# A change to a kernel

A Trainium2 kernel in raw Bass. Each change is traced through the code before it is run; then its result is given, and at the end why.

## The inputs

From the reference program:

~~~python
kernel_name = 'mk_sandwich_d1_jaxref_r4_07a4d1'
_drawn_inputs = setup_inputs
def setup_inputs(seed: int=0):
    np.random.seed(seed)
    _w = jnp.asarray
    def _L0_attn_setup():
        import jax, jax.numpy as jnp
        import numpy as np
        from jax import lax
        BLOCK_LEN = 128
        NEG_INF = -1000000000.0
        key = jax.random.key(seed)
        ks = jax.random.split(key, 8)
        N, L, Dm = (2, 2048, 1024)
        W, H, dh = (256, 16, 64)
        s = lambda fan: 1.0 / np.sqrt(fan)
        return {'inputs': jax.random.normal(ks[0], (N, L, Dm), jnp.float32), 'conv_w': jax.random.normal(ks[1], (3, Dm, 3 * W), jnp.float32) * s(3 * Dm), 'conv_b': jnp.zeros((3 * W,), jnp.float32), 'wq': jax.random.normal(ks[2], (W, H, dh), jnp.float32) * s(W), 'bq': jnp.zeros((H, dh), jnp.float32), 'wk': jax.random.normal(ks[3], (W, H, dh), jnp.float32) * s(W), 'bk': jnp.zeros((H, dh), jnp.float32), 'wv': jax.random.normal(ks[4], (W, H, dh), jnp.float32) * s(W), 'bv': jnp.zeros((H, dh), jnp.float32), 'wo': jax.random.normal(ks[5], (H, dh, W), jnp.float32) * s(H * dh), 'bo': jnp.zeros((W,), jnp.float32), 'proj_w': jax.random.normal(ks[6], (W, Dm), jnp.float32) * s(W), 'proj_b': jnp.zeros((Dm,), jnp.float32)}
    _L0_attn_in = _L0_attn_setup()
    def _L0_ffn_setup():
        import jax, jax.numpy as jnp
        import numpy as np
        LORA_R = 16
        SCALE = 16.0 / np.sqrt(16.0)
        NUM_EXPERTS = 4
        TOP_K = 2
        IN_F = 1024
        OUT_F = 1024
        key = jax.random.key(seed)
        k_x, k_a, k_b, k_r = jax.random.split(key, 4)
        x = jax.random.normal(k_x, (2, 512, IN_F), dtype=jnp.float32)
        A = jax.random.normal(k_a, (NUM_EXPERTS, LORA_R, IN_F), dtype=jnp.float32) * (1.0 / np.sqrt(IN_F))
        B = jax.random.normal(k_b, (NUM_EXPERTS, OUT_F, LORA_R), dtype=jnp.float32) * 0.02
        Wr = jax.random.normal(k_r, (NUM_EXPERTS, IN_F), dtype=jnp.float32) * 0.02
        return {'x': x, 'A': A, 'B': B, 'Wr': Wr}
    _L0_ffn_in = _L0_ffn_setup()
    _d = {'L0_attn_inputs': _L0_attn_in['inputs'], 'L0_attn_conv_w': _L0_attn_in['conv_w'], 'L0_attn_conv_b': _L0_attn_in['conv_b'], 'L0_attn_wq': _L0_attn_in['wq'], 'L0_attn_bq': _L0_attn_in['bq'], 'L0_attn_wk': _L0_attn_in['wk'], 'L0_attn_bk': _L0_attn_in['bk'], 'L0_attn_wv': _L0_attn_in['wv'], 'L0_attn_bv': _L0_attn_in['bv'], 'L0_attn_wo': _L0_attn_in['wo'], 'L0_attn_bo': _L0_attn_in['bo'], 'L0_attn_proj_w': _L0_attn_in['proj_w'], 'L0_attn_proj_b': _L0_attn_in['proj_b'], 'L0_ffn_A': _L0_ffn_in['A'], 'L0_ffn_B': _L0_ffn_in['B'], 'L0_ffn_Wr': _L0_ffn_in['Wr']}
    _x0 = _d['L0_attn_inputs']
    _d['L0_attn_inputs'] = jax.random.normal(jax.random.fold_in(jax.random.key(seed), 1), (4, 512, 1024), dtype=_x0.dtype)
    del _x0
    return _d
def setup_inputs(seed=0):
    import zlib
    import numpy as np
    out = dict(_drawn_inputs(seed))
    spreads = {'L0_attn_conv_b': (0.0, 0.1),
     'L0_attn_bq': (0.0, 0.1),
     'L0_attn_bk': (0.0, 0.1),
     'L0_attn_bv': (0.0, 0.1),
     'L0_attn_bo': (0.0, 0.1),
     'L0_attn_proj_b': (0.0, 0.1)}
    factors = {}
    for name, (base, spread) in spreads.items():
        noise = np.random.default_rng([zlib.crc32(name.encode()), seed]).standard_normal(out[name].shape)
        drawn = base * np.exp(spread * noise) if base else spread * noise
        out[name] = jnp.asarray(drawn.astype(out[name].dtype))
    for name, factor in factors.items():
        out[name] = (out[name] * factor).astype(out[name].dtype)
    return out
~~~

## The kernel

This version passes the check below. Parts that the changes do not touch are left out, as marked.

~~~python
import concourse.bass as bass
from concourse import mybir
from contextlib import ExitStack
F32 = mybir.dt.float32
I32 = mybir.dt.int32
F32R = mybir.dt.float32r
ALU = mybir.AluOpType
ACT = mybir.ActivationFunctionType
AX = mybir.AxisListType
P = 128
NB, L, D = 4, 512, 1024
TB = L // P
KD = D // P
W = 256
KW = W // P
NC = 3 * KW
# ... lines 17 to 22 left out
HP = H // 2
E, R = 4, 16
ER = E * R
# ... lines 26 to 32 left out
CHUNK = 512
HALF = CHUNK // P
HALVES = KD // HALF
SLOTS = FILT * HALVES
ALL = NC * SLOTS
RAW_SLOTS, SPLIT_SLOTS = 4, 7
SUM_LEAD = 1
SUMS = 3
# ... lines 41 to 46 stand in the diff
    (16, "lora_turn", 1), (17, "x1_stats", 1, 1), (18, "x1_stats", 2, 1), (18, "lora_mid", 1), (18, "lora_turn", 2),
    (19, "x1_stats", 3, 1), (20, "norm3", 0, TB), (20, "lora_mid", 2), (20, "lora_turn", 3), (21, "mid_out", 0), (21, "mid_out", 1),
    (22, "lora_mid", 3), (23, "mid_out", 2), (23, "mid_out", 3), (24, "gates", 0, TB), (27, "turn_mid", 0, TB),
    (28, "lora_out", 0, 2, ("side", "turn"), True), (30, "delta_keep", 0, 2), (31, "lora_out", 2, 2), (33, "norm4", 0, TB),
# ... lines 51 to 70 left out
def side(b):
# ... lines 72 to 102 left out
CHUNKS = chunk_names()
# ... lines 104 to 114 left out
LOADED = [k for k, name in enumerate(CHUNKS) if not is_summed(name) and not is_whole(k)]
KEPT = {}
# ... lines 117 to 119 left out
KEEP = list(KEPT.values())
KEPT_AT = {weights: i for i, weights in enumerate(KEPT)}
def low_on_dve(k):
# ... lines 123 to 125 left out
    _, b, c, j, half = name
    turn = C_ORDER.index(c)
    return turn * SLOTS + slot_order(b, turn).index((j, half)) in LOW_ON_DVE_FIRST
class Plan:
# ... lines 130 to 133 left out
        self.bank, self.drain = {}, {}
        self.kept = self.loaded = self.brought = self.split = self.added = 0
# ... lines 136 to 138 left out
    def put(self, *stage):
        self.stages.append(stage)
        self.known.add(stage)
    def at(self, name):
        return [s[1:] for s in self.stages if s[0] == name]
# ... lines 144 to 149 left out
        for _, step in due:
# ... lines 151 to 154 left out
    def take(self, use, kind, *freed):
        turns = self.turns[kind]
        n = len(turns)
        turns.append(freed)
        self.bank[use] = kind, n % 2, turns[n - 2] if n >= 2 else None
    def drained(self, use, kind):
        self.drain[use] = self.turns[kind][-2:]
    def load_chunks(self):
# ... lines 163 to 165 left out
        while self.loaded < len(LOADED):
# ... lines 167 to 170 left out
            if n >= RAW_SLOTS and CHUNKS[LOADED[n - RAW_SLOTS]][:2] == ("conv", 0):
                _, _, c, _, half = CHUNKS[LOADED[n - RAW_SLOTS]]
# ... lines 173 to 183 left out
    def split_chunks(self, upto):
        self.load_chunks()
        while self.added <= min(upto + SUM_LEAD, len(CHUNKS) - 1):
            if CHUNKS[self.added][:2] == ("conv", 0):
                self.put("sum", self.added)
            self.added += 1
        while self.split <= min(upto, len(CHUNKS) - 1):
            k = self.split
            if k >= SPLIT_SLOTS and ("used", k - SPLIT_SLOTS) not in self.known:
                break
            self.split += 1
            if not is_whole(k):
                self.put("split", k)
            self.load_chunks()
    def ahead(self, k):
        upto = k
        while upto + 1 < len(CHUNKS) and upto < k + {"conv": LEAD, "qk": QK_LEAD}.get(CHUNKS[upto + 1][0], SLOW_LEAD):
            upto += 1
        return upto
    def use_chunk(self, *name, over=True):
        k = NUMBER[name]
        if self.later_splits is None:
# ... lines 206 to 212 stand in the diff
            self.over.append((k,))
            self.known.add(("used", k))
    def std(self, norm, b, t0, n):
        self.put("std", norm, b, t0, n)
    def turn_x(self, b, kt):
        self.take(("turn_x", b, kt), "turn", "xt", b, kt)
# ... lines 219 to 223 left out
    def conv(self, b, turn, slot):
        c = C_ORDER[turn]
        if slot == 0 and turn == 1:
            self.drained(("conv", b), "stream")
# ... lines 228 to 235 left out
        for kt in range(KW):
# ... lines 237 to 253 left out
    def project_wo(self, b, h):
        if h == 0:
            self.drained(("project_wo", b), "side")
# ... lines 257 to 271 left out
        for half in range(2):
# ... lines 273 to 307 left out
    def make(self):
# ... lines 309 to 323 stand in the diff
                self.take(("mix_inner", kt), "stream", "inner_low", kt)
                put("mix_inner", kt)
                put("copy_x", 0, kt)
                put("inner_hi", kt)
                put("filter_outer", kt)
            if kt:
                put("x_hi", 0, kt - 1)
            if kt < KD:
                put("inner_lo", kt)
            if kt:
# ... lines 334 to 346 stand in the diff
            done = 0
            for t in range(TB):
                self.tick()
                self.project_v(b, 0, t)
                if t >= 2 and more:
                    put("x_stats", b + 1, 2 * t - 4)
                    put("x_stats", b + 1, 2 * t - 3)
# ... lines 354 to 420 left out
class Signal:
    def __init__(self, sem, events):
        self.sem, self.count, self.raised = sem, {e: i + 1 for i, e in enumerate(events)}, 0
    def __call__(self, *event):
        return self.sem, self.count[event]
    def __contains__(self, event):
        return event in self.count
    def now(self, *event):
        self.raised += 1
        assert self.count[event] == self.raised, event
        return self.sem, 1
# ... lines 432 to 441 left out
        self.engine, self.seen = engine, {}
    def wait_ge(self, sem, value):
        if self.seen.get(sem.name, 0) < value:
            self.engine.wait_ge(sem, value)
            self.seen[sem.name] = value
def build(nc, x, conv_w, wq, wk, wv, wo, proj_w, biases, proj_b, aw, b_t, out):
    with ExitStack() as ctx:
        def sb(name, shape, dt=F32):
            return ctx.enter_context(nc.sbuf_tensor(name, shape, dt))
        def sem(name):
            return ctx.enter_context(nc.semaphore(name))
        ident = sb("ident", [P, P])
        mask = sb("mask", [P, P])
        bias = sb("bias", [P, NC + 3 * HP + KW])
# ... lines 456 to 459 left out
        aw_sb = sb("aw_sb", [P, KD, ER + E])
# ... lines 461 to 483 left out
        work = [sb(f"work{t}", [P, D]) for t in range(TB)]
# ... lines 485 to 492 left out
        norms = {}
        for name in ("ln1", "ln2", "ln3", "ln4"):
            norms[name] = (sb(name + "_mv", [P, TB, 2]), sb(name + "_r", [P, TB]), sb(name + "_nmr", [P, TB]))
        stats = sb("stats", [P, TB, 2, nc.vector.BN_STATS_DIM])
# ... lines 497 to 500 left out
        before = sb("before", [P, TB, E, E])
        rank = sb("rank", [P, TB, E])
        gtop = sb("gtop", [P, TB])
# ... lines 504 to 509 stand in the diff
        aw_shift = sb("aw_shift", [P, TB, ER + E])
        mid2, mid_t = (tile[:, :].rearrange("p (t n) -> p t n", t=TB) for tile in (o_lo, o_hi))
        bank = [ctx.enter_context(nc.psum_tensor(f"bank{i}", [P, 512], F32)) for i in range(8)]
        score_banks, wo_banks = bank[2:4], bank[6:8]
        conv_banks = [bank[2:4], bank[0:2]]
        banks_of = {"stream": bank[0:2], "v": bank[2:4], "turn": bank[4:6], "side": bank[6:8]}
        kept_pairs = nc.dram_tensor("kept_pairs", (len(KEPT), P, 2, CHUNK), F32, kind="Internal").ap()
        plan = Plan()
        stages, at = plan.stages, plan.at
        mixes = conv_out[:, 0:P].rearrange("p (j n) -> p j n", j=2)
        def first_inner(kt):
            kind, i, _ = plan.bank["mix_inner", kt]
# ... lines 522 to 549 left out
        x3_turned = Signal(sem("x3_turned"), tiles_by_half("lora_turn"))
        mid_done = Signal(sem("mid_done"), at("lora_mid"))
# ... lines 552 to 558 stand in the diff
        split_high = Signal(sem("split_high"), at("split"))
        m12_out = Signal(sem("m12_out"), at("conv_out"))
# ... lines 561 to 565 left out
        po_high = Signal(sem("po_high"), [(b, m) for (b,) in at("finish_wo") for m in range(KW)])
# ... lines 567 to 572 left out
        stats_done = Signal(sem("stats_done"), [
            e for s in stages for e in {
                "x_stats": lambda b, t: [("ln1", b, t)],
                "proj_bias": lambda b, t, n: [("ln2", b, t, n)],
                "x1_stats": lambda b, t0, n: [("ln3", b, t) for t in range(t0, t0 + n)],
                "lora_out": lambda b, t0, n: [("ln4", b, t, j) for t in range(t0, t0 + n) for j in range(2)],
            }.get(s[0], lambda *a: [])(*s[1:])])
# ... lines 580 to 585 stand in the diff
        filters = [CHUNKS[k][2:] + (k,) for (k,) in at("sum")]
        outer_full = Signal(sem("outer_full"), [(c, half) for c, j, half, k in filters if j == 3])
        sum_full = Signal(sem("sum_full"), [(k,) for c, j, half, k in filters if j in (1, 2)])
        split_low_dve = Signal(sem("split_low_dve"), [(k,) for (k,) in at("split") if low_on_dve(k)])
# ... lines 590 to 599 left out
        po_low_done = Signal(sem("po_low_done"), [(b, m) for (b,) in at("finish_wo") for m in range(KW)])
        attn_out = Signal(sem("attn_out"), at("proj_bias"))
        aw_summed = Signal(sem("aw_summed"), at("aw_sum"))
# ... lines 603 to 617 left out
        filt_pool = Signal(sem("filt_pool"), at("filter_x"))
        x_scaled_pool = Signal(sem("x_scaled_pool"), [s for s in at("scale_x") if s[0] and s[1] < TB // 2])
        split_low_pool = Signal(sem("split_low_pool"), [(k,) for (k,) in at("split") if not low_on_dve(k)])
        m12_summed = Signal(sem("m12_summed"), [s + (i,) for s in at("conv_out") for i in range(2)])
        prob_full_pool = Signal(sem("prob_full_pool"), [s for s in at("normalise") if s[2] == 0])
        s_raw = [sem(f"s_raw{i}") for i in range(RAW_SLOTS)]
# ... lines 624 to 630 stand in the diff
        whole_full, pair_kept = Arrival(), Arrival()
        for stage, *a in stages:
            if stage == "bring":
                whole_full.expect(s_whole[a[0] % SPLIT_SLOTS], a[0])
            elif stage == "keep":
                pair_kept.expect(s_kept[a[0] % SPLIT_SLOTS], a[0])
            elif stage == "load":
                for _ in range(2 if CHUNKS[a[0]][0] == "qk" else 1):
                    raw_full.expect(s_raw[LOADED.index(a[0]) % RAW_SLOTS], a[0])
            elif stage == "load_tap1":
                for half in range(HALVES):
                    tap1_full.expect(s_tap1[C_ORDER.index(a[0]) % 2][half], a[0], half)
            elif stage == "load_x":
                work_full.expect(s_work[a[1]], "x", *a)
            elif stage == "load_residual":
                work_full.expect(s_work[a[1]], "residual", *a)
# ... lines 647 to 653 stand in the diff
        conv_done = lambda b, turn: chunk_used(NUMBER["conv", b, C_ORDER[turn], J_ORDER[-1], HALVES - 1])
        mid_place = lambda b, t: (*plan.bank["lora_mid", b, t - t % 2][:2], t % 2 * 256)
# ... lines 656 to 661 left out
        norm_done = lambda norm, b, t: next(std_done(*s[:3]) for s in at("std") if s[:2] == (norm, b) and s[2] <= t < s[2] + s[3])
# ... lines 663 to 668 left out
        def tensor_program(pe):
            w = Waits(pe)
            def take(use):
                kind, i, freed = plan.bank[use]
                if freed:
                    w.wait_ge(*bank_free(*freed))
                return banks_of[kind][i]
# ... lines 676 to 689 left out
                return pe.matmul(dst, w_l, m_h, start=False, stop=stop)
            def turn_x(b, kt):
# ... lines 692 to 698 stand in the diff
                dst = take(("mix_inner", kt)).rearrange("p (j n) -> p j n", j=2)
                for j in range(2):
                    w.wait_ge(*mix_steps(j, 2))
                n = P // 2
                for t in range(TB):
# ... lines 704 to 710 stand in the diff
                outer_bank, inner_bank, m2_bank, m3_bank = conv_places(b, turn)
                if slot == 0 and turn >= 2:
                    w.wait_ge(*conv_added(b, turn - 2))
                elif slot == 0 and turn == 1:
                    drained(("conv", b))
                elif slot == 0 and b:
# ... lines 717 to 720 left out
                for i in range(HALF):
                    kt = half * HALF + i
                    w.wait_ge(*f_low(b, kt))
                    cols = slice(i * P, (i + 1) * P)
# ... lines 725 to 741 left out
            def project_qk(b, h, j):
# ... lines 743 to 746 left out
                for kt in range(KW):
                    c = j * KW + kt
                    w.wait_ge(*c_low(b, c_turn(c)))
                    cols = slice(c * P, (c + 1) * P)
# ... lines 751 to 789 left out
            def project_wo(b, h):
# ... lines 791 to 794 left out
                for m in range(KW):
                    cols = slice(m * P, (m + 1) * P)
# ... lines 797 to 817 left out
            def lora_mid(b, t):
                if t % 2 == 0:
                    take(("lora_mid", b, t))
                kind, i, col = mid_place(b, t)
                acc = banks_of[kind][i][:, col:col + ER + E]
                for kt in range(KD):
                    w.wait_ge(*x3_t_full(b, t, kt // 4))
                    ins = pe.matmul(acc, x3_t[:, kt, :], aw_sb[:, kt, :], start=kt == 0, stop=kt == KD - 1)
# ... lines 826 to 832 stand in the diff
                ins.then_inc(*aw_sum_done.now())
            def turn_mid(b, t0, n):
                dst = take(("turn_mid", b, t0))
# ... lines 836 to 839 left out
            def lora_out(b, t0, n):
                w.wait_ge(*mid_ready(b, t0))
                w.wait_ge(*lora_low(1))
                for t in range(t0, t0 + n):
                    for j in range(2):
                        acc = take(("lora_out", b, t, j))
                        cols = slice(j * 512, (j + 1) * 512)
                        pe.matmul(acc[:, :], mid_t[:, t, :], lora_b[0][:, cols], start=True, stop=False)
                        pe.matmul(acc[:, :], mid_t[:, t, :], lora_b[1][:, cols], start=False, stop=True).then_inc(*delta.now(b, t, j))
# ... lines 849 to 856 left out
        def scalar_program(act):
            w = Waits(act)
            def scale_row(norm, b, t, dst, src):
# ... lines 860 to 870 stand in the diff
                    w.wait_ge(*outer_filtered(back(KD, b, kt, 2)[1]))
                elif b:
# ... lines 873 to 876 left out
                act.activation(xt[kt % 2][:, 1:L + 1], dst[:, :], ACT.Copy).then_inc(*xt_full.now(b, kt))
            def inner_hi(kt):
                w.wait_ge(*inner_mixed(kt))
                act.activation(f_hi[:, kt, 1:3, :], first_inner(kt), ACT.Copy).then_inc(*inner_high.now(kt))
            def x_hi(b, kt):
                if b == 0:
                    w.wait_ge(*outer_filtered(kt))
                    act.activation(f_hi[:, kt, 0:4:3, :], first_outer(kt), ACT.Copy).then_inc(*f_high.now(b, kt))
# ... lines 885 to 889 left out
                act.activation(f_hi[:, kt, :, :], filt[:, :, :], ACT.Copy).then_inc(*f_high.now(b, kt))
            def split(k):
# ... lines 892 to 897 left out
                act.activation(w_hi[k % SPLIT_SLOTS][:, 0:n], raw_of(k)[:, 0:n], ACT.Copy).then_inc(*split_high.now(k))
            def lora_weights():
                w.wait_ge(s_lora, 4 * 16)
                for i, src in enumerate(lora_raw):
                    act.activation(lora_b[0][:, i * 512:(i + 1) * 512], src[:, :], ACT.Copy).then_inc(*lora_high.now(i))
# ... lines 903 to 925 left out
            def project_v(b, n, t):
                kind, i, _ = plan.bank["project_v", b, n, t]
# ... lines 928 to 931 left out
            def turn_prob(b, h):
                for g in range(2):
                    kind, i, _ = plan.bank["turn_prob", b, h, g]
# ... lines 935 to 937 left out
                    act.activation(prob_t[:, g, :], banks_of[kind][i][:, :], ACT.Copy).then_inc(*prob_t_full.now(b, h, g))
            def exp(b, h, g, part):
                w.wait_ge(*ntop_done(b, h, g))
                for t in range(part * TB // 2, (part + 1) * TB // 2):
                    ins = act.activation(prob[:, g, t, :], prob[:, g, t, :], ACT.Exp, bias=ntop[:, g, t:t + 1], scale=QK_SCALE,
                                         accum_out=total[:, g, t:t + 1])
                if part:
                    ins.then_inc(*exp_done.now(b, h, g))
            def attend(b, h):
                kind, i, _ = plan.bank["attend", b, h]
# ... lines 948 to 950 left out
                act.activation(o_hi[:, :], banks_of[kind][i][:, :], ACT.Identity, bias=head_bias(2, h)).then_inc(*o_high.now(b, h))
            def finish_wo(b):
                for m in range(KW):
                    w.wait_ge(*wo_done(b, HP - 1))
                    act.activation(po_hi[:, m, :], wo_banks[m][:, :], ACT.Identity, bias=out_bias(m)).then_inc(*po_high.now(b, m))
            def lora_turn(b, t):
                for half in range(2):
                    kind, i, _ = plan.bank["lora_turn", b, t, half]
# ... lines 959 to 961 left out
                    act.activation(x3_t[:, half * 4:(half + 1) * 4, :], banks_of[kind][i][:, :].rearrange("p (k n) -> p k n", n=P),
                                   ACT.Copy).then_inc(*x3_t_full.now(b, t, half))
# ... lines 964 to 967 left out
            def turn_mid(b, t0, n):
                kind, i, _ = plan.bank["turn_mid", b, t0]
                w.wait_ge(*mid_turned(b, t0, n))
                act.activation(mid_t[:, t0:t0 + n, :], banks_of[kind][i][:, 0:n * P].rearrange("p (t n) -> p t n", n=P),
                               ACT.Copy).then_inc(*mid_t_full.now(b, t0, n))
            def delta_keep(b, t0, n):
                for t in range(t0, t0 + n):
                    for j in range(2):
                        kind, i, _ = plan.bank["lora_out", b, t, j]
                        w.wait_ge(*stats_done("ln4", b, t, j))
                        act.activation(y[t][:, j * 512:(j + 1) * 512], banks_of[kind][i][:, :], ACT.Copy).then_inc(*delta_kept.now(b, t, j))
            def out_shift(b, t0, n):
                _, _, nmr = norms["ln4"]
                for t in range(t0, t0 + n):
                    w.wait_ge(*norm_done("ln4", b, t))
                    act.activation(work[t][:, :], work[t][:, :], ACT.Identity, bias=nmr[:, t:t + 1]).then_inc(*x1_shifted.now(b, t))
            def store(b, t0, n):
                for t in range(t0, t0 + n):
                    w.wait_ge(*ln4_added(b, t, 1))
                    act.dma_start(out[b * TB + t], work[t][:, :]).then_inc(s_out[t], 16)
            def keep(k):
                i, n = k % SPLIT_SLOTS, width_of(k)
                w.wait_ge(*split_high(k))
# ... lines 991 to 997 stand in the diff
            }
# ... lines 999 to 1001 left out
        def vector_program(dve):
            w = Waits(dve)
            def std(norm, b, t0, n):
                mv, rr, nmr = norms[norm]
                ts = slice(t0, t0 + n)
                r, h, u = rr[:, ts], varh[:, ts], newton[:, ts]
                step = [0]
                def link(ins):
                    event = (norm, b, t0, n, step[0])
# ... lines 1011 to 1023 stand in the diff
                for _ in range(NEWTON_STEPS):
                    link(dve.tensor_tensor(u, r, r, ALU.mult))
                    link(dve.tensor_tensor(u, u, h, ALU.mult))
                    link(dve.scalar_tensor_tensor(out=r, in0=u, scalar=1.5, in1=r, op0=ALU.subtract, op1=ALU.mult))
                ins = dve.scalar_tensor_tensor(out=nmr[:, ts], in0=mv[:, ts, 0], scalar=-1.0, in1=r, op0=ALU.mult, op1=ALU.mult)
                if norm == "ln4":
                    link(ins)
                    ins = dve.tensor_tensor(nmr[:, ts], nmr[:, ts], norms["ln2"][2][:, ts], ALU.add)
                ins.then_inc(*std_done.now(norm, b, t0))
            def both_halves(t, src):
                dve.bn_stats(stats[:, t, 0, :], src[:, 0:512])
                return dve.bn_stats(stats[:, t, 1, :], src[:, 512:1024])
            def x_stats(b, t):
                w.wait_ge(*work_full("x", b, t))
                both_halves(t, work[t]).then_inc(*stats_done.now("ln1", b, t))
            def scale_x(b, t):
                if t >= TB // 2:
                    _, rr, nmr = norms["ln1"]
# ... lines 1042 to 1047 stand in the diff
                    w.wait_ge(*xt_full(b, kt))
                    w.wait_ge(*f_low(*back(KD, b, kt, 1)))
                    dve.tensor_tensor(filt[:, 1, :], d[1], d[2], ALU.add)
                    dve.tensor_tensor(filt[:, 2, :], d[2], d[1], ALU.subtract).then_inc(*filt_dve.now(b, kt))
            def inner_lo(kt):
# ... lines 1053 to 1055 left out
            def x_lo(b, kt):
# ... lines 1057 to 1063 left out
            def sum_(k):
                _, b, c, j, half = CHUNKS[k]
                cols = slice(half * CHUNK, (half + 1) * CHUNK)
                src = raw_of(k)
                if j == 3:
# ... lines 1069 to 1074 left out
                    dve.tensor_tensor(outer[:, cols], raw_of(first)[:, :], src[:, :], ALU.add).then_inc(*outer_full.now(c, half))
                elif j in (1, 2):
# ... lines 1077 to 1082 left out
                    dve.tensor_tensor(src, outer[:, cols], tap1[c_turn(c) % 2][:, cols],
                                      ALU.add if j == 1 else ALU.subtract).then_inc(*sum_full.now(k))
            def split(k):
# ... lines 1086 to 1090 left out
            def lora_weights():
                for i, src in enumerate(lora_raw):
                    hi, lo = (half[:, i * 512:(i + 1) * 512] for half in lora_b)
# ... lines 1094 to 1100 stand in the diff
                c = C_ORDER[turn]
                outer_bank, inner_bank, m2_bank, m3_bank = conv_places(b, turn)
                if turn:
# ... lines 1104 to 1110 stand in the diff
                w.wait_ge(*m12_summed(b, turn, 1))
                dve.scalar_tensor_tensor(out=conv_out[:, 1:L:2], in0=m12_sums[:, 1, :], scalar=conv_bias(c),
                                         in1=m3_bank[:, L2:L], op0=ALU.add, op1=ALU.subtract).then_inc(*conv_added.now(b, turn))
# ... lines 1114 to 1117 left out
            def project_qk(b, h, j):
                kind, i, _ = plan.bank["project_qk", b, h, j]
# ... lines 1120 to 1123 left out
                dve.tensor_scalar(dst[:, :], banks_of[kind][i][:, :], head_bias(j, h), None, ALU.add).then_inc(*out.now(b, h))
            def scores(b, h):
                for g in range(2):
# ... lines 1127 to 1134 left out
                    dve.tensor_scalar(ntop[:, g, :], top[:, g, :], -QK_SCALE, None, ALU.mult).then_inc(*ntop_done.now(b, h, g))
            def normalise(b, h, g):
                w.wait_ge(*exp_done(b, h, g))
                dve.reciprocal(rtotal[:, g, :], total[:, g, :]).then_inc(*rtotal_done.now(b, h, g))
                if g:
                    w.wait_ge(*rtotal_done(b, h, g))
                    dve.tensor_tensor(prob[:, g, :, :], prob[:, g, :, :],
                                      rtotal[:, g, :].rearrange("p (t o) -> p t o", o=1).broadcast_to([P, TB, P]),
                                      ALU.mult).then_inc(*prob_full_dve.now(b, h, g))
            def o_low(b, h):
                kind, i, _ = plan.bank["attend", b, h]
                w.wait_ge(*o_high(b, h))
                dve.scalar_tensor_tensor(out=o_lo[:, :], in0=banks_of[kind][i][:, :], scalar=head_bias(2, h), in1=o_hi[:, :].bitcast(F32),
                                         op0=ALU.add, op1=ALU.subtract).then_inc(*o_low_done.now(b, h))
            def finish_wo(b):
                for m in range(KW):
                    w.wait_ge(*po_high(b, m))
                    dve.scalar_tensor_tensor(out=po_lo[:, m, :], in0=wo_banks[m][:, :], scalar=out_bias(m), in1=po_hi[:, m, :].bitcast(F32),
                                             op0=ALU.add, op1=ALU.subtract).then_inc(*po_low_done.now(b, m))
            def proj_bias(b, t, n):
                kind, i, _ = plan.bank["project_out", b, t, n]
# ... lines 1156 to 1158 left out
                dve.tensor_tensor(half, banks_of[kind][i][:, :], projb[:, n * 512:(n + 1) * 512], ALU.add).then_inc(*attn_out.now(b, t, n))
                w.wait_ge(*attn_out(b, t, n))
                dve.bn_stats(stats[:, t, n, :], half).then_inc(*stats_done.now("ln2", b, t, n))
            def add_norm2(b, t0, n):
                _, rr, _ = norms["ln2"]
# ... lines 1164 to 1172 left out
            def sum_aw():
                kind, i, _ = plan.bank["aw_sum",]
                w.wait_ge(*aw_sum_done())
                dve.tensor_copy(aw_sum[:, :], banks_of[kind][i][:, 0:ER + E]).then_inc(*aw_summed.now())
            def mid_out(b, t):
                kind, i, col = mid_place(b, t)
                _, rr, nmr = norms["ln3"]
# ... lines 1180 to 1186 left out
                dve.scalar_tensor_tensor(out=lora_in[:, t, :], in0=banks_of[kind][i][:, col:col + ER + E], scalar=rr[:, t:t + 1],
                                         in1=aw_shift[:, t, :], op0=ALU.mult, op1=ALU.add).then_inc(*logits_out.now(b, t))
# ... lines 1189 to 1222 left out
            def lora_out(b, t0, n):
                for t in range(t0, t0 + n):
                    for j in range(2):
                        kind, i, _ = plan.bank["lora_out", b, t, j]
                        w.wait_ge(*delta(b, t, j))
                        dve.bn_stats(stats[:, t, j, :], banks_of[kind][i][:, :]).then_inc(*stats_done.now("ln4", b, t, j))
            def out_scale(b, t0, n):
                _, rr, _ = norms["ln4"]
                w.wait_ge(*norm_done("ln4", b, t0))
                for t in range(t0, t0 + n):
                    w.wait_ge(*x1_shifted(b, t))
                    for j in range(2):
                        kind, i, _ = plan.bank["lora_out", b, t, j]
                        half = work[t][:, j * 512:(j + 1) * 512]
# ... lines 1237 to 1239 left out
                            src = y[t][:, j * 512:(j + 1) * 512]
# ... lines 1241 to 1247 stand in the diff
                "gates": gates, "lora_out": lora_out, "out_scale": out_scale, "aw_sum": sum_aw,
# ... lines 1249 to 1252 left out
        def gpsimd_program(pool):
# ... lines 1254 to 1288 left out
            def filter_x(b, kt):
# ... lines 1290 to 1301 left out
            def scale_x(b, t):
                if b and t < TB // 2:
                    _, rr, nmr = norms["ln1"]
                    w.wait_ge(*norm_done("ln1", b, t))
                    pool.tensor_scalar(work[t][:, :], work[t][:, :], rr[:, t:t + 1], nmr[:, t:t + 1],
                                       ALU.mult, ALU.add).then_inc(*x_scaled_pool.now(b, t))
            def split(k):
# ... lines 1309 to 1319 left out
            def normalise(b, h, g):
                if g == 0:
                    w.wait_ge(*rtotal_done(b, h, g))
                    pool.tensor_tensor(prob[:, g, :, :], prob[:, g, :, :],
                                       rtotal[:, g, :].rearrange("p (t o) -> p t o", o=1).broadcast_to([P, TB, P]),
                                       ALU.mult).then_inc(*prob_full_pool.now(b, h, g))
# ... lines 1326 to 1331 left out
        def sync_program(sp):
# ... lines 1333 to 1338 left out
            def bring(k):
# ... lines 1340 to 1344 left out
                sp.dma_start(w_pair[i][:, :, 0:n].bitcast(F32), kept_pairs[KEPT_AT[weights_of(CHUNKS[k])], :, :, 0:n]).then_inc(s_whole[i], 16)
# ... lines 1346 to 1351 stand in the diff
                    w.wait_ge(*split_high(earlier))
                    w.wait_ge(*split_low(earlier))
                    if CHUNKS[earlier][:2] == ("conv", 0):
                        _, _, c, j, half = CHUNKS[earlier]
                        w.wait_ge(*outer_full(c, half))
                by_tile = slot[:, :].rearrange("p (k n) -> p k n", k=HALF)
                if name[0] == "conv":
                    _, b, c, j, half = name
                    if j == 0:
                        sp.dma_start(by_tile, tap_half(0, c, half)).then_inc(full, 16)
                    else:
                        sp.dma_start(by_tile, tap_half(2, c, half)).then_inc(full, 16)
                elif name[0] == "v":
                    _, b, half, kt = name
                    sp.dma_start(slot[:, :], wv[kt * P:(kt + 1) * P, half * 512:(half + 1) * 512]).then_inc(full, 16)
                elif name[0] == "proj":
                    _, b, half, kt = name
                    sp.dma_start(slot[:, :], proj_w[kt * P:(kt + 1) * P, half * 512:(half + 1) * 512]).then_inc(full, 16)
                elif name[0] == "wo":
                    sp.dma_start(slot[:, 0:KW * P], wo[name[2] * P:(name[2] + 1) * P, :]).then_inc(full, 16)
                else:
                    for j, weights in enumerate((wq, wk)):
                        sp.dma_start(by_tile[:, j * KW:(j + 1) * KW, :], columns_of(weights, name[2] * P, P)).then_inc(full, 16)
            def load_tap1(c):
                i = c_turn(c) % 2
                if c_turn(c) >= 2:
                    w.wait_ge(*sum_full(NUMBER["conv", 0, C_ORDER[c_turn(c) - 2], 2, HALVES - 1]))
# ... lines 1379 to 1381 left out
            def load_x(b, t):
                if b >= 2:
                    w.wait_ge(*stored(b - 2, t))
                elif b:
                    w.wait_ge(*x_turned(0, KD - 1))
                sp.dma_start(work[t][:, :], x[b * TB + t]).then_inc(s_work[t], 16)
            def load_residual(b, t):
                if b + 1 < NB:
                    w.wait_ge(*x_turned(b + 1, KD - 1))
# ... lines 1391 to 1406 stand in the diff
                    run[stage](*args)
# ... lines 1408 to 1441 left out
~~~

## The check

Each version is built for the chip and then run in the instruction-level simulator with its race detector on. The run must end, and the outputs must be finite and agree with the reference within bounds. A version can fail by a data race, a semaphore race, a deadlock, NaN or inf, wrong values, a read of memory that it has not written, or a refusal by the build. The simulator fills memory that was never written with NaN and refuses most reads of bytes that still belong to an earlier tile.

## Change 1, to the kernel above

~~~diff
--- before.py
+++ after.py
@@ -41,6 +41,7 @@
 LOW_ON_DVE_FIRST = {1, 2, 5, 8, 11, 12, 15, 19, 20, 21, 23, 25, 29, 35, 36, 37, 40, 42, 46, 47}
 LEAD, SLOW_LEAD, QK_LEAD, KEEP_LEAD = 5, 3, 2, 2
 LAG = 3
+STATS_ON_ACT = 1
 SIDE = [
     (9, "project_out", ("side", "turn") * 2), (10, "norm2", 0, TB), (12, "add_norm2", 0, 1), (13, "add_norm2", 1, 1),
     (14, "add_norm2", 2, 1), (14, "lora_turn", 0), (15, "add_norm2", 3, 1), (16, "x1_stats", 0, 1), (16, "lora_mid", 0),
@@ -206,7 +207,8 @@
             self.split_chunks(self.ahead(k))
         else:
             self.later_splits = max(self.later_splits, self.ahead(k))
-        while self.kept < len(KEEP) and KEEP[self.kept] <= k + (KEEP_LEAD if name[0] == "conv" else 0):
+        lead = KEEP_LEAD if name[0] == "conv" and k >= HALF - 1 else 0
+        while self.kept < len(KEEP) and KEEP[self.kept] <= k + lead:
             self.put("keep", KEEP[self.kept])
             self.kept += 1
         if over:
@@ -309,15 +311,19 @@
         put = self.put
         for t in range(TB):
             put("load_x", 0, t)
+        put("load_aw")
         put("constants")
         self.load_chunks()
         put("setup")
         for t in range(TB):
-            put("x_stats", 0, t)
+            put("first_stats" if t == STATS_ON_ACT else "x_stats", 0, t)
         self.std("ln1", 0, 0, TB)
-        for t in range(TB):
-            put("scale_x", 0, t)
-        put("small_on_act")
+        for half in range(2):
+            for t in range(TB):
+                put("first_scale", t, half)
+        self.take(("aw_sum",), "turn", "aw_sum")
+        put("aw_sum")
+        self.split_chunks(1)
         for kt in range(KD + 1):
             if kt < KD:
                 self.turn_x(0, kt)
@@ -334,13 +340,10 @@
                 put("x_lo", 0, kt - 1)
             if kt > HALF and kt < KD:
                 self.conv(0, 0, kt - HALF - 1)
-            elif kt == 0:
-                self.split_chunks(1)
         done = HALF - 1
         put("lora_weights")
+        put("small_on_act")
         put("set_up")
-        self.take(("aw_sum",), "turn", "aw_sum")
-        put("aw_sum")
         for b in range(NB):
             more = b + 1 < NB
             self.conv_chunks(b, done, ALL)
@@ -504,6 +507,7 @@
         gexp = sb("gexp", [P, TB, E])
         gate = sb("gate", [P, TB, E])
         gsum = sb("gsum", [P, TB])
+        first_sums = sb("first_sums", [P, 2])
         lora_in = sb("lora_in", [P, TB, ER + E])
         mid, logits = lora_in[:, :, 0:ER], lora_in[:, :, ER:ER + E]
         aw_sum = sb("aw_sum", [P, ER + E])
@@ -552,7 +556,8 @@
         mid_turned = Signal(sem("mid_turned"), at("turn_mid"))
         delta = Signal(sem("delta"), [(b, t, j) for b, t in tiles("lora_out") for j in range(2)])
         aw_sum_done = Signal(sem("aw_sum_done"), at("aw_sum"))
-        x_scaled_act = Signal(sem("x_scaled_act"), [s for s in at("scale_x") if s[0] == 0 and s[1] < TB // 2])
+        x_scaled_act = Signal(sem("x_scaled_act"), [s for s in at("first_scale") if s[0] < TB // 2])
+        first_stats_steps = Signal(sem("first_stats_steps"), [(i,) for i in range(4)])
         xt_full = Signal(sem("xt_full"), at("copy_x"))
         inner_high = Signal(sem("inner_high"), at("inner_hi"))
         f_high = Signal(sem("f_high"), at("x_hi"))
@@ -580,6 +585,7 @@
         std_steps = Signal(sem("std_steps"), [s + (i,) for s in at("std") for i in range(3 + 3 * NEWTON_STEPS + (s[0] == "ln4"))])
         std_done = Signal(sem("std_done"), [s[:3] for s in at("std")])
         x_scaled_dve = Signal(sem("x_scaled_dve"), [s for s in at("scale_x") if s[1] >= TB // 2])
+        first_scaled_dve = Signal(sem("first_scaled_dve"), [s for s in at("first_scale") if s[0] >= TB // 2])
         filt_dve = Signal(sem("filt_dve"), [s for s in at("filter_x") if s[1] == 0])
         inner_low = Signal(sem("inner_low"), at("inner_lo"))
         f_low = Signal(sem("f_low"), at("x_lo"))
@@ -624,7 +630,7 @@
         s_work = [sem(f"s_work{t}") for t in range(TB)]
         s_out = [sem(f"s_out{t}") for t in range(TB)]
         s_tap1 = [[sem(f"s_tap1_{i}_{h}") for h in range(HALVES)] for i in range(2)]
-        s_small, s_lora = sem("s_small"), sem("s_lora")
+        s_small, s_lora, s_aw = sem("s_small"), sem("s_lora"), sem("s_aw")
         s_whole = [sem(f"s_whole{i}") for i in range(SPLIT_SLOTS)]
         s_kept = [sem(f"s_kept{i}") for i in range(SPLIT_SLOTS)]
         raw_full, work_full, stored, tap1_full = Arrival(), Arrival(), Arrival(), Arrival()
@@ -647,7 +653,8 @@
             elif stage == "store":
                 for t in (a[1], a[1] + 1):
                     stored.expect(s_out[t], a[0], t)
-        x_scaled = lambda b, t: x_scaled_dve(b, t) if t >= TB // 2 else x_scaled_pool(b, t) if b else x_scaled_act(b, t)
+        first_scaled = lambda t, half: first_scaled_dve(t, half) if t >= TB // 2 else x_scaled_act(t, half)
+        x_scaled = lambda b, t: x_scaled_dve(b, t) if t >= TB // 2 else x_scaled_pool(b, t)
         prob_full = lambda b, h, g: prob_full_dve(b, h, g) if g else prob_full_pool(b, h, g)
         split_low = lambda k: split_low_dve(k) if low_on_dve(k) else split_low_pool(k)
         raw_ready = lambda k: sum_full(k) if k in SUMMED else raw_full(k)
@@ -692,7 +699,7 @@
                 w.wait_ge(*ident_steps("full"))
                 dst = take(("turn_x", b, kt))
                 for t in range(TB):
-                    w.wait_ge(*x_scaled(b, t))
+                    w.wait_ge(*(x_scaled(b, t) if b else first_scaled(t, kt // HALF)))
                     ins = pe.transpose(dst[:, t * P:(t + 1) * P], work[t][:, kt * P:(kt + 1) * P], ident[:, :])
                 ins.then_inc(*x_turned.now(b, kt))
             def mix_inner(kt):
@@ -704,7 +711,7 @@
                     ins = pe.matmul(dst[:, :, t * n:(t + 1) * n], work[t][:, kt * P:(kt + 1) * P], mixes, start=True, stop=True)
                 ins.then_inc(*inner_mixed.now(kt))
             def set_up():
-                w.wait_ge(s_small, 3 * 16)
+                w.wait_ge(s_small, 2 * 16)
             def conv(b, turn, slot):
                 c = C_ORDER[turn]
                 j, half = slot_order(b, turn)[slot]
@@ -826,7 +833,7 @@
                 ins.then_inc(*mid_done.now(b, t))
             def sum_aw():
                 acc = take(("aw_sum",))
-                w.wait_ge(s_small, 3 * 16)
+                w.wait_ge(s_aw, 16)
                 w.wait_ge(*ones_done())
                 for kt in range(KD):
                     ins = pe.matmul(acc[:, 0:ER + E], ones, aw_sb[:, kt, :], start=kt == 0, stop=kt == KD - 1)
@@ -860,11 +867,23 @@
                 _, rr, nmr = norms[norm]
                 w.wait_ge(*norm_done(norm, b, t))
                 return act.activation(dst, src, ACT.Identity, bias=nmr[:, t:t + 1], scale=rr[:, t:t + 1])
-            def scale_x(b, t):
-                if b == 0 and t < TB // 2:
-                    scale_row("ln1", b, t, work[t][:, :], work[t][:, :]).then_inc(*x_scaled_act.now(b, t))
+            def first_stats(b, t):
+                mv, _, nmr = norms["ln1"]
+                w.wait_ge(*work_full("x", b, t))
+                act.activation(y[0], work[t][:, :], ACT.Copy, accum_out=first_sums[:, 0:1]).then_inc(*first_stats_steps.now(0))
+                w.wait_ge(*first_stats_steps(0))
+                act.activation(mv[:, t, 0:1], first_sums[:, 0:1], ACT.Copy, scale=1.0 / D)
+                act.activation(nmr[:, t:t + 1], first_sums[:, 0:1], ACT.Copy, scale=-1.0 / D).then_inc(*first_stats_steps.now(1))
+                w.wait_ge(*first_stats_steps(1))
+                act.activation(y[0], work[t][:, :], ACT.Square, bias=nmr[:, t:t + 1], accum_out=first_sums[:, 1:2]).then_inc(*first_stats_steps.now(2))
+                w.wait_ge(*first_stats_steps(2))
+                act.activation(mv[:, t, 1:2], first_sums[:, 1:2], ACT.Copy, scale=1.0 / D).then_inc(*first_stats_steps.now(3))
+            def first_scale(t, half):
+                if t < TB // 2:
+                    cols = slice(half * 512, (half + 1) * 512)
+                    scale_row("ln1", 0, t, work[t][:, cols], work[t][:, cols]).then_inc(*x_scaled_act.now(t, half))
             def small_on_act():
-                w.wait_ge(s_small, 3 * 16)
+                w.wait_ge(s_small, 2 * 16)
             def copy_x(b, kt):
                 w.wait_ge(*x_turned(b, kt))
                 if b == 0 and kt >= 2 or b == 1 and kt < 2:
@@ -991,7 +1010,7 @@
                 w.wait_ge(*split_low(k))
                 act.dma_start(kept_pairs[KEPT_AT[weights_of(CHUNKS[k])], :, :, 0:n], w_pair[i][:, :, 0:n].bitcast(F32)).then_inc(s_kept[i], 16)
             run = {
-                "scale_x": scale_x, "small_on_act": small_on_act, "copy_x": copy_x, "inner_hi": inner_hi, "x_hi": x_hi, "split": split,
+                "first_stats": first_stats, "first_scale": first_scale, "small_on_act": small_on_act, "copy_x": copy_x, "inner_hi": inner_hi, "x_hi": x_hi, "split": split,
                 "lora_weights": lora_weights, "conv_out": conv_out_, "conv_split": conv_split, "project_v": project_v,
                 "turn_prob": turn_prob, "exp": exp, "attend": attend, "finish_wo": finish_wo, "keep": keep, "store": store,
                 "lora_turn": lora_turn, "gates": gates, "turn_mid": turn_mid, "delta_keep": delta_keep, "out_shift": out_shift,
@@ -1011,13 +1030,17 @@
                     ins.then_inc(*std_steps.now(*event))
                     w.wait_ge(*std_steps(*event))
                     step[0] += 1
+                by_act = [STATS_ON_ACT] if (norm, b) == ("ln1", 0) else []
                 for t in range(t0, t0 + n):
-                    if norm in ("ln1", "ln3"):
+                    if t in by_act:
+                        w.wait_ge(*first_stats_steps(3))
+                    elif norm in ("ln1", "ln3"):
                         w.wait_ge(*stats_done(norm, b, t))
                     else:
                         w.wait_ge(*stats_done(norm, b, t, 1))
                 for t in range(t0, t0 + n):
-                    ins = dve.bn_aggr(mv[:, t, :], stats[:, t, :, :])
+                    if t not in by_act:
+                        ins = dve.bn_aggr(mv[:, t, :], stats[:, t, :, :])
                 link(ins)
                 link(dve.tensor_scalar(h, mv[:, ts, 1], EPS, 0.5, ALU.add, ALU.mult))
                 link(dve.tensor_scalar(r.bitcast(I32), h.bitcast(I32), -0.5, GUESS, ALU.mult, ALU.add))
@@ -1042,6 +1065,13 @@
                     w.wait_ge(*norm_done("ln1", b, t))
                     dve.tensor_scalar(work[t][:, :], work[t][:, :], rr[:, t:t + 1], nmr[:, t:t + 1],
                                       ALU.mult, ALU.add).then_inc(*x_scaled_dve.now(b, t))
+            def first_scale(t, half):
+                if t >= TB // 2:
+                    _, rr, nmr = norms["ln1"]
+                    cols = slice(half * 512, (half + 1) * 512)
+                    w.wait_ge(*norm_done("ln1", 0, t))
+                    dve.tensor_scalar(work[t][:, cols], work[t][:, cols], rr[:, t:t + 1], nmr[:, t:t + 1],
+                                      ALU.mult, ALU.add).then_inc(*first_scaled_dve.now(t, half))
             def filter_x(b, kt):
                 if kt == 0:
                     d = [xt[0][:, a:a + L - 1:2] for a in range(3)]
@@ -1094,7 +1124,7 @@
                     w.wait_ge(*lora_high(i))
                     dve.tensor_tensor(lo, src[:, :], hi.bitcast(F32), ALU.subtract).then_inc(*lora_low.now(i))
             def set_up():
-                w.wait_ge(s_small, 3 * 16)
+                w.wait_ge(s_small, 2 * 16)
                 w.wait_ge(*mask_steps("full"))
                 w.wait_ge(*before_steps(E - 1))
             def conv_add(b, turn):
@@ -1104,7 +1134,7 @@
                     w.wait_ge(*c_low(b, turn - 1))
                 elif b:
                     w.wait_ge(*prob_turned(b - 1, HP - 1, 1))
-                w.wait_ge(s_small, 3 * 16)
+                w.wait_ge(s_small, 2 * 16)
                 w.wait_ge(*m12_summed(b, turn, 0))
                 dve.scalar_tensor_tensor(out=conv_out[:, 0:L:2], in0=outer_bank[:, 0:L2], scalar=conv_bias(c),
                                          in1=m12_sums[:, 0, :], op0=ALU.add, op1=ALU.add).then_inc(*even_out.now(b, turn))
@@ -1241,7 +1271,7 @@
                         dve.scalar_tensor_tensor(out=half, in0=src, scalar=rr[:, t:t + 1], in1=half,
                                                  op0=ALU.mult, op1=ALU.add).then_inc(*ln4_added.now(b, t, j))
             run = {
-                "std": std, "x_stats": x_stats, "scale_x": scale_x, "filter_x": filter_x, "inner_lo": inner_lo, "x_lo": x_lo, "sum": sum_, "split": split,
+                "std": std, "x_stats": x_stats, "first_scale": first_scale, "scale_x": scale_x, "filter_x": filter_x, "inner_lo": inner_lo, "x_lo": x_lo, "sum": sum_, "split": split,
                 "lora_weights": lora_weights, "set_up": set_up, "conv_add": conv_add, "conv_split": conv_split,
                 "project_qk": project_qk, "scores": scores, "normalise": normalise, "o_low": o_low,
                 "finish_wo": finish_wo, "proj_bias": proj_bias, "add_norm2": add_norm2, "x1_stats": x1_stats, "mid_out": mid_out,
@@ -1346,6 +1376,9 @@
             def load(k):
                 name = CHUNKS[k]
                 n = LOADED.index(k)
+                if n == 0:
+                    for t in range(TB - 1):
+                        w.wait_ge(*work_full("x", 0, t))
                 slot, full = raw_slots[n % RAW_SLOTS], s_raw[n % RAW_SLOTS]
                 if n >= RAW_SLOTS:
                     earlier = LOADED[n - RAW_SLOTS]
@@ -1391,16 +1424,17 @@
                 else:
                     w.wait_ge(*stored(b - 1, t))
                 sp.dma_start(work[t][:, :], x[b * TB + t]).then_inc(s_work[t], 16)
+            def load_aw():
+                sp.dma_start(aw_sb[:, :, :], aw.rearrange("(k p) n -> p k n", p=P)).then_inc(s_aw, 16)
             def setup():
                 sp.dma_start(bias[:, :], biases).then_inc(s_small, 16)
                 sp.dma_start(projb[:, :], proj_b).then_inc(s_small, 16)
-                sp.dma_start(aw_sb[:, :, :], aw.rearrange("(k p) n -> p k n", p=P)).then_inc(s_small, 16)
                 for rows in (slice(0, ER), slice(ER, 2 * ER)):
                     for i, half in enumerate(lora_raw):
                         sp.dma_start(half[rows, :], b_t[:, i * 512:(i + 1) * 512]).then_inc(s_lora, 16)
             run = {
                 "load": load, "bring": bring, "load_tap1": load_tap1, "load_x": load_x, "load_residual": load_residual,
-                "setup": setup,
+                "load_aw": load_aw, "setup": setup,
             }
             for stage, *args in stages:
                 if stage in run:
~~~

### Trace

1. Hunks in order.
- `STATS_ON_ACT = 1`, one tile index.
- `use_chunk`: keep lead is 0 for conv chunks below `HALF - 1` = 3.
- `make`: `load_aw` added, tile 1 uses `first_stats`, `first_scale` in halves, `aw_sum` and `split_chunks(1)` moved before the kt loop, `small_on_act` moved after it.
- `first_sums` [P, 2].
- Signals: `x_scaled_act` re-keyed; `first_stats_steps`, `first_scaled_dve`, `s_aw` new.
- `x_scaled`/`first_scaled` lambdas and the `turn_x` wait.
- Every printed `s_small` wait drops from 48 to 32; `sum_aw` waits `s_aw`.
- ScalarE: `first_stats` and `first_scale`, scratch in `y[0]`.
- VectorE: `std` skips tile 1; `first_scale` added.
- SP: the first chunk load waits for x tiles 0..2; the aw DMA is split from `setup`.

2. Keep lead. Could a split wait for a keep placed behind it on the same ScalarE queue? There are 7 split slots, and split k reuses the slot of k-7. New order: use 0 puts splits up to 5, then keep 0, if that chunk is in KEEP. Use 1 puts split 6. Use 2 puts split 7, slot 0; then keep 2. Use 3 puts split 8, then keep 3. Use 4 puts split 9, with keep 2 ahead. The lead is back at 2 from there on. The lead became 0, not a deferral to k=3, so no cycle forms.

3. Bank order. `take(("aw_sum",), "turn", "aw_sum")` is now turn 0, bank 4. `turn_x(0,0)` is turn 1, bank 5. `turn_x(0,1)` is turn 2, bank 4, and waits `bank_free("aw_sum")`, so that TensorE cannot write while VectorE copies. `turn_x(0,7)` is turn 8, bank 4. After the loop 9 takes have been made, as before, so later parities stand. The printed readers take their bank from `plan.bank`, not from kt. The body of `bank_free` is left out, but its key is the same as before.

4. Does the early `aw_sum` hang? PE waits `s_aw` >= 16 and `ones_done`. `load_aw` is issued on SP right after four x loads that need nothing. `constants` is placed before `aw_sum` in the stages. VectorE's `sum_aw` waits for PE, and PE at that place needs no output of VectorE's later stages. `aw_sb` is later read by `lora_mid` on the same PE queue, behind the `s_aw` wait. The code making `ones` is left out.

5. `s_small` now gets two DMAs, 32. Waits printed: PE `set_up`, ScalarE `small_on_act`, VectorE `set_up` and `conv_add`, all 2*16. A leftover 48 would hang; none is printed. `small_on_act` guards ScalarE's bias reads. In the kt loop ScalarE runs copies, splits and keeps, none with a bias from `bias`, so its move past the loop opens nothing.

6. `first_stats` on tile 1. It waits for the x DMA. Copy with `accum_out` gives the sum and step 0 is awaited. Next come mv mean = sum/1024 and nmr = -sum/1024, with step 1 on the latter and a wait. Square with bias nmr gives the sum of (x-mean)^2, step 2, wait; then mv var = that/1024, step 3. This matches a mean and population variance pair. The mean write has no increment of its own. Does VectorE see it? The Trainium skill's PSUM page says the ScalarE queue is strict FIFO, and the value-3 and value-4 increments come after two more awaited ScalarE instructions. `first_stats_steps(3)` is count 4, and `std` waits for it before reading mv.

7. `std` for ln1, batch 0: t=0, 2, 3 wait `stats_done`, whose list comes from `x_stats` stages and so has no (0,1). `bn_aggr` skips t=1, and the last `ins` is t=3, so `link(ins)` has its instruction. `std` later overwrites nmr[:, 1]; ScalarE's Square read it before step 2, which is before step 3. Ordered.

8. `first_scale` order is half 0 of t=0..3, then half 1. ScalarE increments (0,0),(1,0),(0,1),(1,1), counts 1..4; VectorE (2,0),(3,0),(2,1),(3,1). The list comes from `at("first_scale")` in the same order, so `now` agrees. `turn_x(0,kt)` waits half kt//4: kt=3 reads columns 384..511, half 0; kt=4 reads 512.., half 1; kt=7 ends at 1023. `mix_inner(kt)` has no wait on work, but it follows `turn_x(0,kt)` on PE, which has waited for the same half of all four tiles. For b>=1, `x_scaled` chooses VectorE or Pool, as the `scale_x` lists do.

9. Scratch `y[0]`. Who else touches these bytes? Its definition is left out. Printed uses are `delta_keep` writes and `out_scale` reads, far later. If it shared bytes with a buffer filled by an early DMA, such as `tap1`, this write would race, since the new SP waits cover only the x arrivals. If it shares only with compute-written buffers after `std`, `first_stats_steps(3)` orders it. No printed line shows an alias. Two writes of `y[0]` by ScalarE are separated by step 0 and step 1 waits. Its width fits, because `y[t][:, 512:1024]` is used.

10. Operands. `accum_out` is already used with Exp; Copy and Square take it the same way by the skill's description of ACTIVATE. `first_sums` is 8 bytes wide per partition. `Square` is a listed function. All operands are in SBUF.

11. SP wait: `n == 0` waits for x tiles 0, 1, 2, whose loads are already issued on SP; they complete without help. `load_x` of batch 1 comes much later, so these `s_work` waits meet only their first increment.

12. The moved `split_chunks(1)` puts sums up to chunk 2 and splits 0 and 1 before `copy_x(0,0)`. They need raw DMAs in the four initially free slots and `tap1`, none of which waits for the transposes. ScalarE's split waits on data, and VectorE's `sum` follows `first_scale`; no loop back to `copy_x`.

13. Weighing: no printed line gives a fault. The riskiest new access is the scratch write to `y[0]`, whose placement is unseen; its VectorE-side ordering is closed by `w.wait_ge(*first_stats_steps(3))`. Next is `turn_x(0,1)` over the aw_sum bank, closed by `bank_free`. The forecast is a pass, with a residual chance of a race through an unseen alias of `y[0]`.

Verdict before the run: it passes the check (chance of passing: 77 in 100).

### Result

The version passed the check. It also gave the right result on a Trainium2 chip.

## Why change 1 passed

A near version failed with a data race:

~~~text
PsumBankConflict: PSUM bank conflict (core 0): PE WRITE(bank7) and the earlier Activation READ(bank7) both use PSUM bank 7, partitions 0-31, and nothing orders them: the earlier instruction is Activation instruction #276 and engine PE is only synchronized with Activation instructions through #275.
Prior Instruction I-6237 : ACT Activation out=[dt.float32r@po_hi_set+512:[[1024, 128], [1, 512]]] in=[dt.float32@bank7_set:[[512, 128], [1, 512]], dt.float32@bias_set+31:[[32, 128], [1, 1]], 1, 0] func=ActivationFunctionType.Identity  update:S[po_high]++1
[cut]
~~~

From that version to this one:

~~~diff
--- before.py
+++ after.py
@@ -322,5 +322,5 @@
             for t in range(TB):
                 put("first_scale", t, half)
-        self.take(("aw_sum",), "side", "aw_sum")
+        self.take(("aw_sum",), "turn", "aw_sum")
         put("aw_sum")
         self.split_chunks(1)
~~~

The easiest place to break is the rotation of PSUM banks. `take` picks `n % 2` from the number of earlier takes of a kind and waits only for the user two takes back. The new early `aw_sum` sits in "turn". Together with the eight `turn_x(0, kt)` takes it makes nine there, as before, and "side" gains no take, so its later parity is unchanged.

The near version took `aw_sum` from "side", which shifts every later side use by one bank. `finish_wo` does not follow the rotation: it reads `wo_banks[m]`, that is bank6 for m=0 and bank7 for m=1. The message names the m=1 read: `po_hi_set+512` from `bank7_set`, instruction #276. PE was ordered only through #275, likely the m=0 read.

The PE writer is not named. It is likely the first side half of `project_out`, which needs only m=0 to start. With the passing parity that write would fall on bank6, which m=0 has released; shifted by one it falls on bank7. Its lines are left out.

The deciding rule is in the code: a fixed-bank user needs the parity that its successor assumes, where that successor starts after a wait for only one of the banks. A PSUM skill page says that two engines on one bank and quadrant at once collide, and the message reports such an unordered pair.

The trace in hindsight. The forecast was right. Step 3 decided it: it recounted nine "turn" takes and the `bank_free("aw_sum")` wait. It never looked at "side", where `finish_wo` reads fixed `wo_banks[m]`.

Step 2 is false in "The lead is back at 2 from there on": the code gives `KEEP_LEAD` only when `name[0] == "conv"`, otherwise 0.

Step 6 miscounts when it puts two awaited ScalarE instructions before the value-3 increment: that increment is on the `Square` itself, so only the nmr copy is awaited before it, and two are awaited before value 4, the one `std` waits for. Step 6 closed the mean write with strict FIFO, a queue order that does not by itself prove completion, together with the value-4 increment that `std` waits for. The passing runs raise no objection to it. Step 9's doubt about an alias of `y[0]` rested on a left-out definition; the race detector found no unordered access. Steps 3 and 4 also leaned on left-out lines, `bank_free` and the code making `ones`.

To carry over. When a use of a two-bank rotation is added or moved, recount the parity of that kind, and check every user that reads its banks by fixed index and the first take that follows it.
